# Reordering of GpSimd and ScalarE work in the B/C convolution phase (softplus tail, score evacuation, weight and tap splits), with semaphore set-up tidied

A Trainium2 kernel in raw Bass, reviewed for correctness before it was run.

## The reference

~~~python
import numpy as np
import jax
import jax.numpy as jnp
def _softmax(x, axis=-1):
    return jax.nn.softmax(x, axis=axis)
def _gelu(x):
    return jax.nn.gelu(x, approximate=True)
def _silu(x):
    return jax.nn.silu(x)
def _sigmoid(x):
    return jax.nn.sigmoid(x)
def _layernorm(x, axis=-1, eps=1e-05):
    m = jnp.mean(x, axis=axis, keepdims=True)
    v = jnp.var(x, axis=axis, keepdims=True)
    return (x - m) / jnp.sqrt(v + eps)
def _scatter_add(tgt, idx, src, axis=0):
    return tgt.at[idx].add(src)
def _segment_sum(src, seg, n):
    return jax.ops.segment_sum(src, seg, n)
kernel_name = 'mk_seq_postln_d1_jaxref_r8_635b28'
def setup_inputs(seed: int=0):
    np.random.seed(seed)
    _w = jnp.asarray
    def _L0_attn_setup():
        import jax, jax.numpy as jnp
        import numpy as np
        HID = 512
        NH = 128
        HD = 64
        DIN = NH * HD
        G = 8
        N = 128
        K = 4
        CS = 32
        EPS = 1e-05
        GROUP_SIZE = DIN // G
        CONV_DIM = DIN + 2 * G * N
        PROJ = DIN + CONV_DIM + NH
        def segment_sum(x):
            k = x.shape[-1]
            xe = jnp.broadcast_to(x[..., None], x.shape + (k,))
            xe = jnp.where(jnp.tril(jnp.ones((k, k), bool), -1), xe, 0.0)
            s = jnp.cumsum(xe, axis=-2)
            return jnp.where(jnp.tril(jnp.ones((k, k), bool), 0), s, -jnp.inf)
        key = jax.random.key(seed)
        ks = jax.random.split(key, 9)
        std = 0.02
        return {'hidden_states': jax.random.normal(ks[0], (2, 256, HID), jnp.float32), 'in_proj_w': jax.random.normal(ks[1], (PROJ, HID), jnp.float32) * std, 'conv_w': jax.random.normal(ks[2], (CONV_DIM, 1, K), jnp.float32) * 0.1, 'conv_b': jax.random.normal(ks[3], (CONV_DIM,), jnp.float32) * 0.01, 'dt_bias': jax.random.uniform(ks[4], (NH,), jnp.float32, -4.0, -2.0), 'A_log': jnp.log(jax.random.uniform(ks[5], (NH,), jnp.float32, 1.0, 16.0)), 'D': jnp.ones((NH,), jnp.float32), 'norm_w': jnp.ones((DIN,), jnp.float32), 'out_proj_w': jax.random.normal(ks[8], (HID, DIN), jnp.float32) * std}
    _L0_attn_in = _L0_attn_setup()
    def _L0_ffn_setup():
        import jax, jax.numpy as jnp
        import numpy as np
        H = 512
        I = 1376
        B, S = (4, 256)
        def _dequant(wq, scale):
            return wq.astype(jnp.float32) * scale[:, None]
        key = jax.random.key(seed)
        ks = jax.random.split(key, 7)
        x = jax.random.normal(ks[0], (B, S, H), dtype=jnp.float32)
        gate_wq = jax.random.randint(ks[1], (I, H), -127, 128, dtype=jnp.int32)
        up_wq = jax.random.randint(ks[2], (I, H), -127, 128, dtype=jnp.int32)
        down_wq = jax.random.randint(ks[3], (H, I), -127, 128, dtype=jnp.int32)
        gate_scale = jax.random.uniform(ks[4], (I,), dtype=jnp.float32) * 0.01 + 0.0001
        up_scale = jax.random.uniform(ks[5], (I,), dtype=jnp.float32) * 0.01 + 0.0001
        down_scale = jax.random.uniform(ks[6], (H,), dtype=jnp.float32) * 0.01 + 0.0001
        return {'x': x, 'gate_wq': gate_wq, 'gate_scale': gate_scale, 'up_wq': up_wq, 'up_scale': up_scale, 'down_wq': down_wq, 'down_scale': down_scale}
    _L0_ffn_in = _L0_ffn_setup()
    _d = {'L0_attn_hidden_states': _L0_attn_in['hidden_states'], 'L0_attn_in_proj_w': _L0_attn_in['in_proj_w'], 'L0_attn_conv_w': _L0_attn_in['conv_w'], 'L0_attn_conv_b': _L0_attn_in['conv_b'], 'L0_attn_dt_bias': _L0_attn_in['dt_bias'], 'L0_attn_A_log': _L0_attn_in['A_log'], 'L0_attn_D': _L0_attn_in['D'], 'L0_attn_norm_w': _L0_attn_in['norm_w'], 'L0_attn_out_proj_w': _L0_attn_in['out_proj_w'], 'L0_ffn_gate_wq': _L0_ffn_in['gate_wq'], 'L0_ffn_gate_scale': _L0_ffn_in['gate_scale'], 'L0_ffn_up_wq': _L0_ffn_in['up_wq'], 'L0_ffn_up_scale': _L0_ffn_in['up_scale'], 'L0_ffn_down_wq': _L0_ffn_in['down_wq'], 'L0_ffn_down_scale': _L0_ffn_in['down_scale']}
    _x0 = _d['L0_attn_hidden_states']
    _d['L0_attn_hidden_states'] = jax.random.normal(jax.random.fold_in(jax.random.key(seed), 1), (4, 256, 512), dtype=_x0.dtype)
    del _x0
    return _d
def reference(L0_attn_hidden_states, L0_attn_in_proj_w, L0_attn_conv_w, L0_attn_conv_b, L0_attn_dt_bias, L0_attn_A_log, L0_attn_D, L0_attn_norm_w, L0_attn_out_proj_w, L0_ffn_gate_wq, L0_ffn_gate_scale, L0_ffn_up_wq, L0_ffn_up_scale, L0_ffn_down_wq, L0_ffn_down_scale):
    def _L0_attn_ref(hidden_states, in_proj_w, conv_w, conv_b, dt_bias, A_log, D, norm_w, out_proj_w):
        import jax, jax.numpy as jnp
        import numpy as np
        HID = 512
        NH = 128
        HD = 64
        DIN = NH * HD
        G = 8
        N = 128
        K = 4
        CS = 32
        EPS = 1e-05
        GROUP_SIZE = DIN // G
        CONV_DIM = DIN + 2 * G * N
        PROJ = DIN + CONV_DIM + NH
        def segment_sum(x):
            k = x.shape[-1]
            xe = jnp.broadcast_to(x[..., None], x.shape + (k,))
            xe = jnp.where(jnp.tril(jnp.ones((k, k), bool), -1), xe, 0.0)
            s = jnp.cumsum(xe, axis=-2)
            return jnp.where(jnp.tril(jnp.ones((k, k), bool), 0), s, -jnp.inf)
        b, l, _ = hidden_states.shape
        zxbcdt = hidden_states @ in_proj_w.T
        gate = zxbcdt[..., :DIN]
        xBC = zxbcdt[..., DIN:DIN + CONV_DIM]
        dt = zxbcdt[..., DIN + CONV_DIM:]
        conv = jax.lax.conv_general_dilated(jnp.transpose(xBC, (0, 2, 1)), conv_w, (1,), [(K - 1, 0)], feature_group_count=CONV_DIM, dimension_numbers=('NCH', 'OIH', 'NCH'))
        xBC = jax.nn.silu(jnp.transpose(conv + conv_b[None, :, None], (0, 2, 1)))
        x = xBC[..., :DIN].reshape(b, l, NH, HD)
        B = xBC[..., DIN:DIN + G * N].reshape(b, l, G, N)
        C = xBC[..., DIN + G * N:].reshape(b, l, G, N)
        B = jnp.repeat(B, NH // G, axis=2)
        C = jnp.repeat(C, NH // G, axis=2)
        A = -jnp.exp(A_log)
        dt = jax.nn.softplus(dt + dt_bias)
        pad = (CS - l % CS) % CS
        def padl(t):
            return jnp.pad(t, [(0, 0), (0, pad)] + [(0, 0)] * (t.ndim - 2))
        D_res = D[None, None, :, None] * padl(x)
        xs = x * dt[..., None]
        Adt = A[None, None, :] * dt
        nc = (l + pad) // CS
        def chunk(t):
            return padl(t).reshape((b, nc, CS) + t.shape[2:])
        xs, B, C = (chunk(xs), chunk(B), chunk(C))
        Ac = jnp.transpose(chunk(Adt), (0, 3, 1, 2))
        A_cumsum = jnp.cumsum(Ac, axis=-1)
        L = jnp.exp(segment_sum(Ac))
        Gm = jnp.einsum('bcihn,bcjhn->bhcij', C, B)
        Y_diag = jnp.einsum('bhcij,bcjhd->bcihd', Gm * L, xs)
        decay_states = jnp.exp(A_cumsum[..., -1:] - A_cumsum)
        states = jnp.einsum('bckhn,bhck,bckhd->bchdn', B, decay_states, xs)
        A_tail = jnp.pad(A_cumsum[..., -1], ((0, 0), (0, 0), (1, 0)))
        decay_chunk = jnp.exp(segment_sum(A_tail))
        states = jnp.concatenate([jnp.zeros_like(states[:, :1]), states], axis=1)
        new_states = jnp.einsum('bhzc,bchdn->bzhdn', decay_chunk, states)
        states = new_states[:, :-1]
        state_decay = jnp.exp(A_cumsum)
        Y_off = jnp.einsum('bckhn,bchdn,bhck->bckhd', C, states, state_decay)
        y = (Y_diag + Y_off).reshape(b, l + pad, NH, HD) + D_res
        y = y[:, :l].reshape(b, l, DIN)
        y = y * jax.nn.silu(gate)
        yg = y.reshape(b, l, G, GROUP_SIZE)
        var = jnp.mean(yg * yg, axis=-1, keepdims=True)
        y = (yg * jax.lax.rsqrt(var + EPS)).reshape(b, l, DIN) * norm_w
        return y @ out_proj_w.T
    def _L0_ffn_ref(x, gate_wq, gate_scale, up_wq, up_scale, down_wq, down_scale):
        import jax, jax.numpy as jnp
        import numpy as np
        H = 512
        I = 1376
        B, S = (4, 256)
        def _dequant(wq, scale):
            return wq.astype(jnp.float32) * scale[:, None]
        gate_w = _dequant(gate_wq, gate_scale)
        up_w = _dequant(up_wq, up_scale)
        down_w = _dequant(down_wq, down_scale)
        g = jnp.einsum('bsh,ih->bsi', x, gate_w)
        u = jnp.einsum('bsh,ih->bsi', x, up_w)
        return jnp.einsum('bsi,hi->bsh', g * u, down_w)
    x = L0_attn_hidden_states
    x = _layernorm(x + _L0_attn_ref(x, L0_attn_in_proj_w, L0_attn_conv_w, L0_attn_conv_b, L0_attn_dt_bias, L0_attn_A_log, L0_attn_D, L0_attn_norm_w, L0_attn_out_proj_w), axis=-1)
    x = _layernorm(x + _L0_ffn_ref(x, L0_ffn_gate_wq, L0_ffn_gate_scale, L0_ffn_up_wq, L0_ffn_up_scale, L0_ffn_down_wq, L0_ffn_down_scale), axis=-1)
    return x
_drawn_inputs = setup_inputs
def setup_inputs(seed=0):
    import zlib
    import numpy as np
    out = dict(_drawn_inputs(seed))
    spreads = {'L0_attn_D': (1.0, 0.2), 'L0_attn_norm_w': (1.0, 0.2)}
    factors = {}
    for name, (base, spread) in spreads.items():
        noise = np.random.default_rng([zlib.crc32(name.encode()), seed]).standard_normal(out[name].shape)
        drawn = base * np.exp(spread * noise) if base else spread * noise
        out[name] = jnp.asarray(drawn.astype(out[name].dtype))
    for name, factor in factors.items():
        out[name] = (out[name] * factor).astype(out[name].dtype)
    return out
~~~

## The kernel before

This version passed the check below.

Parts that the change does not touch are left out, as marked.

~~~python
from contextlib import ExitStack
import numpy as np
import concourse.bass as bass
from concourse import mybir
P = 128
F32, F32R, BF16, I32 = mybir.dt.float32, mybir.dt.float32r, mybir.dt.bfloat16, mybir.dt.int32
ALU = mybir.AluOpType
ACT = mybir.ActivationFunctionType
AX = mybir.AxisListType
BATCH, L, HID = 4, 256, 512
TOK = BATCH * L
NH, HD, NG, NST = 128, 64, 8, 128
DIN = NH * HD
TAPS = 4
EPS = 1e-5
KC = HID // P
TT = TOK // P
NBLK = DIN // P
GB = NBLK // NG
HALF = TOK // 2
SC = L + P
FFN = 1376
FB = -(-FFN // P)
LATE = 8
MASKED = -1.0e30
MG = 4
FIRST = 1
def seq_of(s):
    return 4 * s - 2
def build(nc, hid_t, hid_n, dt_pack, bc_pack, in_pack, out_pack, gu_pack, down_pack, ffn_scale,
          down_scale, s_const, v_const, causal, ident_in, out):
    g_scratch = nc.dram_tensor("g_scratch", [NG, P, BATCH * SC], F32).ap()
    cum_scratch = nc.dram_tensor("cum_scratch", [3, NH, TOK], BF16).ap()
    with ExitStack() as ctx:
        def sb(name, shape, dt=F32):
            return ctx.enter_context(nc.sbuf_tensor(name, shape, dt))
        def sem(name):
            return ctx.enter_context(nc.semaphore(name))
# ... lines 39 to 83 left out
        ip = ctx.enter_context(nc.psum_tensor("ip", [P, 2, 512], F32))
        tr = ctx.enter_context(nc.psum_tensor("tr", [P, 2, 512], F32))
        df = ctx.enter_context(nc.psum_tensor("df", [P, 2, 512], F32))
        yp = ctx.enter_context(nc.psum_tensor("yp", [P, 2, 512], F32))
        SS = 448
        x_in, c_in, acc_in, g_in = [sem(f"x_in{c}") for c in range(KC)], sem("c_in"), sem("acc_in"), sem("g_in")
        raw_in = [sem("raw_in_even"), sem("raw_in_odd")]
        wo_in = [sem("wo_in_even"), sem("wo_in_odd")]
        sv_in = [sem("sv_in0"), sem("sv_in1")]
        g_stored = [sem("g_stored_even"), sem("g_stored_odd")]
        cum_stored, out_stored = sem("cum_stored"), sem("out_stored")
        pool_const, x_hi_done, x_lo_done = sem("pool_const"), sem("x_hi_done"), sem("x_lo_done")
        w_hi_done, w_lo_done, prm_done = sem("w_hi_done"), sem("w_lo_done"), sem("prm_done")
        wo_scaled = sem("wo_scaled")
        wo_hi_done, wo_lo_done = sem("wo_hi_done"), sem("wo_lo_done")
        ip_done, ip_free = sem("ip_done"), sem("ip_free")
        dt_pool = sem("dt_pool")
        dt_act, dt_dve, dt_ready, parts_done = sem("dt_act"), sem("dt_dve"), sem("dt_ready"), sem("parts_done")
        tap0_done, conv_done, tanh_done, silu_done = sem("tap0_done"), sem("conv_done"), sem("tanh_done"), sem("silu_done")
        gtanh_done = sem("gtanh_done")
        g_mm, g_evac, g_masked = sem("g_mm"), sem("g_evac"), sem("g_masked")
        tr_done, tr_free = sem("tr_done"), sem("tr_free")
        diff_done, exp_done, m_done, diag_done = sem("diff_done"), sem("exp_done"), sem("m_done"), sem("diag_done")
        y_free, y_mul = sem("y_free"), sem("y_mul")
        yhi_done, ylo_done, yt_used = sem("yhi_done"), sem("ylo_done"), sem("yt_used")
        sq_done, red_done, ss_done, ms_done, inv_done = (sem(n) for n in ("sq_done", "red_done", "ss_done", "ms_done", "inv_done"))
        out_done, out_free = sem("out_done"), sem("out_free")
        stat_done, aggr_done, normed = sem("stat_done"), sem("aggr_done"), sem("normed")
        ln_step, ln_var, ln_inv, ln_out = sem("ln_step"), sem("ln_var"), sem("ln_inv"), sem("ln_out")
        fsc_done, dsc_in = sem("fsc_done"), sem("dsc_in")
        xt_done, xt_hi, xt_lo = sem("xt_done"), sem("xt_hi"), sem("xt_lo")
        f_raw_in, fd_raw_in = [sem("f_raw_in_even"), sem("f_raw_in_odd")], [sem("fd_raw_in_even"), sem("fd_raw_in_odd")]
        f_hi, f_lo, fd_hi, fd_lo = sem("f_hi"), sem("f_lo"), sem("fd_hi"), sem("fd_lo")
        fg_done, fu_done, fg_evac, fh_done = sem("fg_done"), sem("fu_done"), sem("fg_evac"), sem("fh_done")
        h_hi, h_lo, h_used, fo_done, fo_free, fo_step = (sem(n) for n in ("h_hi", "h_lo", "h_used", "fo_done", "fo_free", "fo_step"))
        def late_down(n):
            return x_hi[:, n - LATE, 0:HID], x_lo[:, n - LATE, 0:HID]
        block = ctx.enter_context(nc.Block())
        def r(ap):
            return ap.bitcast(F32R)
        def bc_bank(j):
            return (ip if j < 2 else yp)[:, j % 2, :]
        def bc_act(par):
            return x_act if par else g_act
        def chunk_tile(c):
            return c // 2, 4 * (c % 2)
        @block.sync
        def _(sp):
            sp.dma_start(w_raw[:, 0, 0:HID], dt_pack[:, 0:HID]).then_inc(raw_in[0], 16)
            for c in range(KC):
                sp.dma_start(x_raw[:, c, :], hid_t[:, c, :]).then_inc(x_in[c], 16)
            sp.dma_start(w_raw[:, 1, :], bc_pack[0]).then_inc(raw_in[1], 16)
            sp.dma_start(dtp[:, :], dt_pack[:, HID:HID + 2]).then_inc(c_in, 16)
# ... lines 137 to 157 left out
            load_bc(3, 1)
            with sp.Fori(2, 4) as pair:
                for par in range(2):
                    load_bc(pair * 2 + par, par)
# ... lines 162 to 188 left out
            def one(k, par, ahead=2):
                if ahead >= 2:
                    load_in(k + 2, 1 - par)
                if ahead >= 1:
                    load_out(k + 1, 1 - par)
                    for q in range(2):
                        sp.wait_ge(diff_done, k * 8 + 4 * (q + 1))
                        load_sv(k + 1, q)
            with sp.Fori(0, NG - 1) as g:
                with sp.Fori(0, GB // 2) as pair:
                    for par in range(2):
                        one(g * GB + pair * 2 + par, par)
                sp.wait_ge(m_done, (g + 1) * (8 * GB))
                sp.dma_start(g_sb[:, :, :], g_scratch[g + 1]).then_inc(g_in, 16)
            with sp.Fori(0, GB // 2 - 1) as pair:
                for par in range(2):
                    one(pair * 2 + (par + (NG - 1) * GB), par)
            one(NBLK - 2, 0, ahead=1)
            def load_gu(n, par):
                if isinstance(n, int) and n < 2:
                    sp.wait_ge(w_lo_done, NBLK + 9)
                else:
                    sp.wait_ge(f_lo, n - 1)
                sp.dma_start(w_raw[:, par, 0:1024].bitcast(I32), gu_pack[n]).then_inc(f_raw_in[par], 16)
            def load_down(n, par):
                if isinstance(n, int) and n == 0:
                    sp.wait_ge(wo_lo_done, 2 + 2 * NBLK)
                    sp.wait_ge(y_free, 2 + 2 * NBLK)
                    sp.wait_ge(wo_hi_done, NBLK)
                elif isinstance(n, int) and n == 1:
                    pass
                else:
# ... lines 221 to 225 left out
            load_down(1, 1)
            with sp.Fori(1, LATE // 2) as pair:
                for par in range(2):
                    load_gu(pair * 2 + par, par)
                    load_down(pair * 2 + par, par)
            for n in range(LATE, FB):
                load_gu(n, n % 2)
                load_down(n, n % 2)
            sp.wait_ge(red_done, NG * TT + 1)
            sp.dma_start(dsc, down_scale.broadcast_to([P, HID])).then_inc(dsc_in, 16)
            def store_out(t):
                sp.wait_ge(normed, t + (TT + 1))
                sp.dma_start(out[:, t, :], acc[:, t, :]).then_inc(out_stored, 16)
            with sp.Fori(0, TT) as t:
                store_out(t)
            sp.wait_ge(out_stored, 16 * TT)
        @block.gpsimd
        def _(pool):
            pool.memset(ones[:, :], 1.0).then_inc(pool_const, 1)
            pool.memset(scan_ones, 1.0).then_inc(pool_const, 1)
            pool.memset(neg_half[:, :], -0.5).then_inc(pool_const, 1)
            def split_lo(s, par, cols, taps):
                if taps:
                    pool.wait_ge(ip_free, (s - 1) * 4 - 2)
# ... lines 250 to 254 left out
                                       ALU.mult).then_inc(prm_done, 1)
            def inverse_std(n):
                t = n % TT
                pool.wait_ge(ln_var, n + 1)
                pool.tensor_tensor(std_inv[:, t:t + 1], var[:, t:t + 1], neg_half[:, t:t + 1],
                                   ALU.pow).then_inc(ln_inv, 1)
            def mask_g(g, par):
                m = mask[:, :].rearrange("p (a c) -> p a c", a=3)
                for b in range(BATCH):
                    pool.wait_ge(g_evac, g * 4 + (b + 3))
                    o = g_stage[:, par, b, :].rearrange("p (a c) -> p a c", a=3)
                    pool.tensor_tensor(o, o, m, ALU.mult).then_inc(g_masked, 1)
            pool.wait_ge(w_hi_done, 1)
            pool.tensor_tensor(r(w_lo[:, 0, 0:HID]), w_raw[:, 0, 0:HID], w_hi[:, 0, 0:HID],
                               ALU.subtract).then_inc(w_lo_done, 1)
            pool.sem_inc(prm_done, 1)
            pool.sem_inc(wo_lo_done, 2)
            pool.sem_inc(y_mul, FIRST)
            pool.wait_ge(w_hi_done, 2)
            pool.tensor_tensor(r(w_lo[:, 1, :]), w_raw[:, 1, 0:1024], w_hi[:, 1, :], ALU.subtract).then_inc(w_lo_done, 1)
            pool.tensor_scalar(prm[:, 1, :], w_raw[:, 1, 1024:1034], 0.5, None, ALU.mult).then_inc(prm_done, 1)
            split_lo(2, 0, 1024, 10)
            split_lo(3, 1, 1024, 10)
            mask_g(0, 0)
            with pool.Fori(2, 4) as pair:
                for par in range(2):
                    split_lo(pair * 2 + par, par, 1024, 10)
                    mask_g(pair * 2 + (par - 3), 1 - par)
            split_lo(8, 0, 1024, 10)
            pool.wait_ge(dt_dve, 7)
            pool.tensor_tensor(dt_l[:, :], dt_l[:, :], dt_t[:, :], ALU.mult).then_inc(dt_pool, 1)
            pool.wait_ge(dt_pool, 1)
            pool.tensor_tensor(dt_l[:, :], dt_l[:, :], dt_e[:, :], ALU.mult).then_inc(dt_pool, 1)
            pool.wait_ge(dt_pool, 2)
            pool.tensor_tensor(dt_l[:, :], dt_l[:, :], dt_relu[:, :], ALU.add).then_inc(dt_ready, 1)
            pool.wait_ge(dt_ready, 1)
            pool.tensor_scalar(dt_t[:, :], dt_l[:, :], rate[:, 0:1], -1.0, ALU.mult, ALU.mult).then_inc(dt_pool, 1)
            mask_g(5, 1)
            split_lo(9, 1, 1024, 5)
            mask_g(6, 0)
            split_lo(10, 0, 1024, 5)
            mask_g(7, 1)
            def inverse_roots(g, final=False):
                for t in range(TT):
                    pool.wait_ge(ms_done, g * TT + (t + 2))
                    pool.tensor_tensor(inv[:, t:t + 1], ms[:, t:t + 1], neg_half[:, t:t + 1],
                                       ALU.pow).then_inc(inv_done, 1)
                    if final:
                        inverse_std(t)
            def gated(k, q, par, kk, g):
                o = slice(q * HALF, (q + 1) * HALF)
                pool.wait_ge(ylo_done, g * (2 * TT) + 1)
                pool.wait_ge(ip_free, k * 4 + (37 + q))
                pool.wait_ge(y_free, k * 2 + (q + 3))
                pool.tensor_tensor(y_sb[:, bass.ds(kk, 1), o], x_act[:, par, o].unsqueeze(1),
                                   g_act[:, par, o].unsqueeze(1), ALU.mult).then_inc(y_mul, 1)
            def one(k, par, kk, g, ahead=True):
                pool.wait_ge(wo_hi_done, k + 1)
                pool.tensor_tensor(r(wo_lo[:, bass.ds(kk, 1), :]), wo_raw[:, par, 0:HID].unsqueeze(1),
                                   wo_hi[:, bass.ds(kk, 1), :], ALU.subtract).then_inc(wo_lo_done, 2)
                if ahead:
                    split_lo(k + 11, 1 - par, 1024, 5)
                gated(k, 0, par, kk, g)
                gated(k, 1, par, kk, g)
            for par in range(2):
                pool.wait_ge(g_stored[par], 16 * NG // 2)
            with pool.Fori(0, NG - 1) as g:
                with pool.Fori(0, GB // 2) as pair:
                    for par in range(2):
                        one(g * GB + pair * 2 + par, par, pair * 2 + par, g)
                inverse_roots(g)
            with pool.Fori(0, GB // 2 - 1) as pair:
                for par in range(2):
                    one(pair * 2 + ((NG - 1) * GB + par), par, pair * 2 + par, NG - 1)
# ... lines 329 to 334 left out
        def _(act):
            act.sem_inc(exp_done, 2)
            act.sem_inc(g_evac, 2)
            act.sem_inc(fg_evac, FIRST)
            act.wait_ge(raw_in[0], 16)
            act.copy(r(w_hi[:, 0, 0:HID]), w_raw[:, 0, 0:HID]).then_inc(w_hi_done, 1)
# ... lines 341 to 348 left out
            act.copy(r(w_hi[:, 1, :]), w_raw[:, 1, 0:1024]).then_inc(w_hi_done, 1)
            act.wait_ge(c_in, 16 * 8)
            act.activation(rate[:, :], dtp[:, 1:2], ACT.Exp).then_inc(dt_act, 1)
            for q in range(2):
                act.wait_ge(ip_done, q + 1)
                act.activation(dt_e[:, q * HALF:(q + 1) * HALF], ip[:, q, :], ACT.Abs,
                               bias=dtp[:, 0:1]).then_inc(dt_act, 1)
            act.wait_ge(dt_act, 3)
            act.activation(dt_e[:, :], dt_e[:, :], ACT.Exp, scale=-1.0).then_inc(dt_act, 1)
            def tap0(seq, c, bank, buf, col, par):
                act.wait_ge(ip_done, seq + 1)
                act.wait_ge(silu_done, c + 1)
                act.activation(xc[:, buf, :], bank, ACT.Identity, bias=prm[:, par, col + 4:col + 5],
                               scale=prm[:, par, col + 3:col + 4]).then_inc(tap0_done, 1)
            def tanh(seq, buf, dst):
                act.wait_ge(ip_free, seq + 1)
                act.activation(dst, xc[:, buf, :], ACT.Tanh).then_inc(tanh_done, 1)
            def stage_g(g, par, b, first=False):
                act.wait_ge(g_mm, g * 4 + (b + 1))
                if b == 0 and not first:
                    act.wait_ge(g_stored[par], (g - par) * 8)
                act.copy(g_stage[:, par, b, :], df[:, b % 2, 0:SC]).then_inc(g_evac, 1)
            def conv_bc(s, par, stage=0):
                for j in range(1, 5):
                    if j < 4:
                        tap0(s * 4 + (j - 2), s * 4 + (j - 4), bc_bank(j), j % 2, 5 * (j // 2), par)
                    else:
                        act.wait_ge(prm_done, s + 2)
                        tap0(s * 4 + 2, s * 4, bc_bank(0), 0, 0, 1 - par)
                    if stage and 2 <= j < 4:
                        stage_g(s - 2, par, j - 2, first=(stage == 1))
                    i = j - 1
                    tanh(s * 4 + (i - 2), i % 2, bc_act(par)[:, i // 2, (i % 2) * HALF:(i % 2 + 1) * HALF])
                split_hi(s + 2, par)
                if stage:
                    stage_g(s - 2, par, 2)
                    stage_g(s - 2, par, 3)
            split_hi(2, 0)
            act.wait_ge(prm_done, 2)
            tap0(2, 0, bc_bank(0), 0, 0, 1)
            conv_bc(1, 1)
            act.wait_ge(dt_act, 4)
            act.activation(dt_l[:, :], dt_e[:, :], ACT.Ln, bias=ones[:, 0:1]).then_inc(dt_act, 1)
            conv_bc(2, 0, stage=1)
            conv_bc(3, 1, stage=1)
            with act.Fori(2, 4) as pair:
                for par in range(2):
                    conv_bc(pair * 2 + par, par, stage=2)
            conv_bc(8, 0, stage=2)
            def gate_tanh(k, q, par):
                act.wait_ge(ip_done, k * 4 + (37 + q))
                act.activation(g_act[:, par, q * HALF:(q + 1) * HALF], ip[:, q, :], ACT.Tanh,
                               scale=0.5).then_inc(gtanh_done, 1)
            def x_tap0(k, q, par):
                tap0(k * 4 + (34 + q), k * 2 + (32 + q), ip[:, q, :], q, 0, 1 - par)
            def x_tanh(k, q, par):
                tanh(k * 4 + (34 + q), q, x_act[:, par, q * HALF:(q + 1) * HALF])
            x_tap0(0, 1, 0)
            stage_g(7, 1, 0)
            x_tanh(0, 0, 0)
            stage_g(7, 1, 1)
            x_tanh(0, 1, 0)
            stage_g(7, 1, 2)
            stage_g(7, 1, 3)
            gate_tanh(0, 0, 0)
            gate_tanh(0, 1, 0)
# ... lines 415 to 420 left out
            def y_hi(g, c):
                t, b0 = chunk_tile(c)
                act.wait_ge(y_mul, g * (2 * GB) + (2 * GB + (t >= TT // 2)))
                act.wait_ge(yt_used if c % 2 == 0 else out_done, g * TT + (t + 1))
                act.copy(r(yt_hi[:, c % 2, :, :]), y_sb[:, b0:b0 + 4, t * P:(t + 1) * P]).then_inc(yhi_done, 1)
            def one(k, par, kk, g, ahead=2, last=False):
# ... lines 427 to 435 left out
                act.wait_ge(wo_scaled, k + 1)
                act.wait_ge(out_done, g * TT + 1)
                act.copy(r(wo_hi[:, bass.ds(kk, 1), :]), wo_raw[:, par, 0:HID].unsqueeze(1)).then_inc(wo_hi_done, 1)
                if ahead:
# ... lines 440 to 456 left out
            def burst(g, final=False):
                def square(t):
                    act.wait_ge(red_done, g * TT + (t + 1))
                    act.activation(sq[:, :, :], y_sb[:, :, t * P:(t + 1) * P], ACT.Square).then_inc(sq_done, 1)
                square(0)
# ... lines 462 to 464 left out
                for t in range(TT):
                    if t + 1 < TT:
                        y_hi(g, 2 * t + 2)
                        square(t + 1)
                        y_hi(g, 2 * t + 3)
                    if final and t >= 2:
                        turned_hi(t - 2)
            def gu_hi(n, par):
                act.wait_ge(f_raw_in[par], (n - par) * 8 + 16)
                if isinstance(n, int) and n < 2:
                    act.wait_ge(ip_done, seq_of(NBLK + 9))
                else:
                    act.wait_ge(fu_done, n * 2 - 2)
                act.copy(r(w_hi[:, par, :]), w_raw[:, par, 0:1024].bitcast(I32)).then_inc(f_hi, 1)
            def turned_hi(t):
                act.wait_ge(xt_done, t + 1)
                act.copy(r(x_hi[:, :, t * P:(t + 1) * P]),
                         tr[:, t % 2, :].rearrange("p (k t) -> p k t", k=KC)).then_inc(xt_hi, 1)
            with act.Fori(0, NG - 1) as g:
                with act.Fori(0, GB // 2 - 1) as pair:
                    for par in range(2):
                        one(g * GB + pair * 2 + par, par, pair * 2 + par, g)
                one(g * GB + (GB - 2), 0, GB - 2, g)
                one(g * GB + (GB - 1), 1, GB - 1, g, last=True)
                burst(g)
            with act.Fori(0, GB // 2 - 1) as pair:
                for par in range(2):
                    one(pair * 2 + ((NG - 1) * GB + par), par, pair * 2 + par, NG - 1)
# ... lines 493 to 498 left out
            def gate_out(n, q):
                act.wait_ge(fg_done, n * 2 + (q + 1))
                act.wait_ge(fh_done, n * 2 + (q + 1))
                act.copy(xc[:, 0, :], ip[:, 0, :]).then_inc(fg_evac, 1)
            turned_hi(TT - 2)
            gate_out(0, 0)
            turned_hi(TT - 1)
            act.wait_ge(out_done, NG * TT + 1)
            down_hi(0, 0, wo_hi[:, 0, :])
            down_hi(1, 1, wo_hi[:, 1, :])
            gate_out(0, 1)
            with act.Fori(1, LATE // 2) as pair:
                for par in range(2):
                    n = pair * 2 + par
# ... lines 513 to 521 left out
            def h_split(t, c, par):
                nb = min(4, FB - 4 * c)
                if c == 1 and not (isinstance(t, int) and t == 0):
                    act.wait_ge(fo_done, t)
                elif c == 2 or not (isinstance(t, int) and t == 0):
                    act.wait_ge(h_used, t * 2 + c // 2)
                act.copy(r(yt_hi[:, par, 0:nb, :]), h_sb[:, 4 * c:4 * c + nb, bass.ts(t, P)]).then_inc(h_hi, 1)
            act.wait_ge(fh_done, 2 * LATE + 1)
            h_split(0, 0, 0)
            h_split(0, 1, 1)
            act.wait_ge(fu_done, 2 * FB - 1)
            down_hi(LATE, 0, late_down(LATE)[0])
            down_hi(LATE + 1, 1, late_down(LATE + 1)[0])
            gate_out(FB - 1, 1)
            act.wait_ge(fh_done, 2 * FB + 1)
            h_split(0, 2, 0)
            down_hi(LATE + 2, 0, late_down(LATE + 2)[0])
            for c in range(3):
                h_split(1, c, (1 + c) % 2)
            with act.Fori(1, TT // 2) as pair:
                for i in range(6):
                    h_split(pair * 2 + i // 3, i % 3, i % 2)
        @block.vector
        def _(dve):
            dve.sem_inc(silu_done, 2)
            dve.sem_inc(y_free, 2)
            dve.sem_inc(out_free, 2)
            for done in (ylo_done, ms_done, red_done, fh_done):
                dve.sem_inc(done, FIRST)
            for c in range(KC):
                dve.wait_ge(x_hi_done, c + 1)
                dve.tensor_tensor(r(x_lo[:, c, :]), x_raw[:, c, :], x_hi[:, c, :], ALU.subtract).then_inc(x_lo_done, 1)
            dve.wait_ge(c_in, 16 * 8)
            for q in range(2):
                dve.wait_ge(ip_done, q + 1)
                dve.wait_ge(dt_act, q + 2)
                dve.tensor_scalar(dt_relu[:, q * HALF:(q + 1) * HALF], ip[:, q, :], dtp[:, 0:1], 0.0,
                                  ALU.add, ALU.max).then_inc(ip_free, 1)
            def tap(c, s, bank, buf, col, par):
                o = xc[:, buf, :].rearrange("p (b t) -> p b t", b=2)
                i = bank.rearrange("p (b t) -> p b t", b=2)
                if s == 1:
                    dve.wait_ge(tap0_done, c + 1)
                else:
                    dve.wait_ge(conv_done, c * 2 + (s - 1))
                dve.scalar_tensor_tensor(o[:, :, s:], i[:, :, :L - s], prm[:, par, col + 3 - s:col + 4 - s],
                                         o[:, :, s:], ALU.mult,
                                         ALU.add).then_inc(conv_done if s < TAPS - 1 else ip_free, 1)
            def silu(c, buf, dst):
                dve.wait_ge(tanh_done, c + 1)
                dve.scalar_tensor_tensor(dst, dst, 1.0, xc[:, buf, :], ALU.add, ALU.mult).then_inc(silu_done, 1)
            def last_silu(s, par):
                silu(s * 4 - 1, 1, bc_act(par)[:, 1, HALF:TOK])
            def conv_bc(s, par, first=False, reciprocals=False):
                for j in range(4):
                    if reciprocals:
# ... lines 578 to 582 left out
                    if j >= 1:
                        i = j - 1
                        silu(s * 4 + (i - 4), i % 2, bc_act(par)[:, i // 2, (i % 2) * HALF:(i % 2 + 1) * HALF])
                    elif not first:
                        last_silu(s - 1, 1 - par)
                    for back in (2, 3):
                        tap(s * 4 + (j - 4), back, bc_bank(j), j % 2, 5 * (j // 2), par)
            conv_bc(1, 1, first=True)
            conv_bc(2, 0)
            dve.wait_ge(dt_act, 4)
# ... lines 593 to 598 left out
            conv_bc(3, 1, reciprocals=True)
            with dve.Fori(2, 4) as pair:
                for par in range(2):
                    conv_bc(pair * 2 + par, par)
# ... lines 603 to 690 left out
            def burst(g, final=False):
                def rest(c):
                    t, b0 = chunk_tile(c)
                    dve.wait_ge(yhi_done, g * (2 * TT) + (c + 1))
                    dve.tensor_tensor(r(yt_lo[:, c % 2, :, :]), y_sb[:, b0:b0 + 4, t * P:(t + 1) * P],
                                      yt_hi[:, c % 2, :, :], ALU.subtract).then_inc(ylo_done, 1)
                def sum_squares(t):
                    dve.wait_ge(sq_done, g * TT + (t + 1))
                    dve.wait_ge(ss_done, g * TT + (t + 1))
                    dve.tensor_reduce(red[:, :], sq[:, :, :].rearrange("p k t -> p t k"), AX.X,
                                      ALU.add).then_inc(red_done, 1)
                rest(0)
                rest(1)
# ... lines 704 to 712 left out
                for t in range(TT):
                    dve.wait_ge(ss_done, g * TT + (t + 2))
                    dve.tensor_scalar(ms[:, t:t + 1], df[:, 0, SS + t:SS + t + 1], 1.0 / (GB * P), 4 * EPS,
                                      ALU.mult, ALU.add).then_inc(ms_done, 1)
                    if t + 1 < TT:
                        rest(2 * t + 2)
                        sum_squares(t + 1)
                    dve.wait_ge(out_done, g * TT + (t + 2))
                    dve.wait_ge(inv_done, g * TT + (t + 1))
                    dve.scalar_tensor_tensor(acc[:, t, :], ip[:, t % 2, :], inv[:, t:t + 1], acc[:, t, :],
# ... lines 723 to 731 left out
            def moments(n):
# ... lines 733 to 736 left out
                dve.wait_ge(aggr_done, n + 1)
                dve.tensor_scalar(var[:, t:t + 1], mv[:, t, 1:2], EPS, None, ALU.add).then_inc(ln_var, 1)
            def normalize(n):
                t = n % TT
                dve.wait_ge(ln_inv, n + 1)
                dve.tensor_scalar(acc[:, t, :], acc[:, t, :], mv[:, t, 0:1], std_inv[:, t:t + 1], ALU.subtract,
                                  ALU.mult).then_inc(normed, 1)
# ... lines 744 to 752 left out
            dve.wait_ge(acc_in, 16)
            with dve.Fori(0, NG - 1) as g:
                with dve.Fori(0, GB // 2 - 1) as pair:
                    for par in range(2):
                        one(g * GB + pair * 2 + par, par, g)
                one(g * GB + (GB - 2), 0, g)
                one(g * GB + (GB - 1), 1, g, last=True)
                burst(g)
            with dve.Fori(0, GB // 2 - 1) as pair:
                for par in range(2):
                    one(pair * 2 + ((NG - 1) * GB + par), par, NG - 1)
# ... lines 764 to 772 left out
            def times_up(n, q):
                dve.wait_ge(fg_evac, n * 2 + (q + 2))
                dve.wait_ge(fu_done, n * 2 + (q + 1))
                dve.scalar_tensor_tensor(h_sb[:, bass.ds(n, 1), q * HALF:(q + 1) * HALF], ip[:, 1, :].unsqueeze(1),
                                         fsc[:, 0, bass.ds(n, 1)], xc[:, 0, :].unsqueeze(1), ALU.mult,
                                         ALU.mult).then_inc(fh_done, 1)
            dve.tensor_tensor(fsc[:, 0, :], fsc[:, 0, :], fsc[:, 1, :], ALU.mult).then_inc(fsc_done, 1)
            turned_lo(TT - 2)
# ... lines 781 to 785 left out
            times_up(0, 1)
            with dve.Fori(1, LATE // 2) as pair:
                for par in range(2):
                    n = pair * 2 + par
# ... lines 790 to 798 left out
            def h_rest(t, c, par):
                nb = min(4, FB - 4 * c)
                dve.wait_ge(h_hi, t * 3 + (c + 1))
                dve.tensor_tensor(r(yt_lo[:, par, 0:nb, :]), h_sb[:, 4 * c:4 * c + nb, bass.ts(t, P)],
                                  yt_hi[:, par, 0:nb, :], ALU.subtract).then_inc(h_lo, 1)
            dve.wait_ge(fh_done, 2 * LATE + 1)
            h_rest(0, 0, 0)
            h_rest(0, 1, 1)
            down_lo(LATE, 0, *late_down(LATE)[::-1])
            down_lo(LATE + 1, 1, *late_down(LATE + 1)[::-1])
            times_up(FB - 1, 1)
            dve.wait_ge(fh_done, 2 * FB + 1)
            dve.sem_inc(fo_free, 2)
            h_rest(0, 2, 0)
            down_lo(LATE + 2, 0, *late_down(LATE + 2)[::-1])
            for t in range(TT):
                if t + 1 < TT:
                    h_rest(t + 1, 0, (t + 1) % 2)
                    h_rest(t + 1, 1, t % 2)
                dve.wait_ge(fo_done, t + 1)
                if t == 0:
                    dve.wait_ge(dsc_in, 16)
                dve.tensor_tensor(xc[:, 0, :], ip[:, t % 2, :], dsc, ALU.mult).then_inc(fo_free, 1)
                dve.wait_ge(fo_free, t + 3)
                dve.tensor_tensor(acc[:, t, :], acc[:, t, :], xc[:, 0, :], ALU.add).then_inc(fo_step, 1)
                if t + 1 < TT:
                    h_rest(t + 1, 2, (t + 1) % 2)
                dve.wait_ge(fo_step, t + 1)
                moments(TT + t)
                normalize(TT + t)
        @block.tensor
        def _(pe):
            pe.sem_inc(diag_done, 2)
            for done in (out_done, yt_used, ss_done):
                pe.sem_inc(done, FIRST)
            def project(par, part, q, bank):
                n = 0
                for c in range(KC):
                    at = part * HID + c * P
                    for w, x in ((w_hi, x_hi), (w_hi, x_lo), (w_lo, x_hi)):
                        last = pe.matmul(bank, r(w[:, par, at:at + P]), r(x[:, c, q * HALF:(q + 1) * HALF]),
                                         start=(n == 0), stop=(n == 3 * KC - 1))
                        n += 1
                return last
            def unit(s, par, j):
                if j == 0:
                    pe.wait_ge(w_lo_done, s + 1)
                pe.wait_ge(ip_free, s * 4 + (j - 3))
                project(par, j // 2, j % 2, ip[:, j % 2, :]).then_inc(ip_done, 1)
            def bc_unit(s, par, j):
                if j == 0:
                    pe.wait_ge(w_lo_done, s + 1)
                pe.wait_ge(ip_free, s * 4 + (j - 5))
                project(par, j // 2, j % 2, bc_bank(j)).then_inc(ip_done, 1)
            for q in range(2):
                for i, (w, x) in enumerate(((w_hi, x_hi), (w_lo, x_hi), (w_hi, x_lo))):
                    for c in range(KC):
                        if q == 0 and i == 0:
                            pe.wait_ge(x_hi_done, c + 1)
                        if q == 0 and i == 1 and c == 0:
                            pe.wait_ge(w_lo_done, 1)
                        if q == 0 and i == 2:
                            pe.wait_ge(x_lo_done, c + 1)
                        last = pe.matmul(ip[:, q, :], r(w[:, 0, c * P:(c + 1) * P]), r(x[:, c, q * HALF:(q + 1) * HALF]),
                                         start=(i == 0 and c == 0), stop=(i == 2 and c == KC - 1))
                last.then_inc(ip_done, 1)
            pe.wait_ge(w_lo_done, 2)
# ... lines 866 to 878 left out
            def step(g, par, of):
# ... lines 880 to 886 left out
                group_scores(g, par, 3)
            with pe.Fori(0, NG // 2 - 1) as pair:
                for par in range(2):
                    step(pair * 2 + par, par, bc_unit)
# ... lines 891 to 931 left out
            def one(k, par, g, ahead=True):
                pe.wait_ge(ms_done, g * TT + 1)
                for b in range(BATCH):
                    differences(k, b)
# ... lines 936 to 951 left out
            def burst(g, read, final=False):
                pe.wait_ge(wo_lo_done, g * (2 * GB) + (2 * GB + 2))
                for c in range(2 * TT):
                    t, b0 = chunk_tile(c)
                    if c == 0:
                        pe.wait_ge(ip_free, read if final else read - 1)
                        pe.wait_ge(yhi_done, g * (2 * TT) + 1)
                    elif c == 2 and not final:
                        pe.wait_ge(ip_free, read)
                    if c > 0:
                        pe.wait_ge(ylo_done, g * (2 * TT) + (c + 2))
                    if c % 2 == 0 and t >= 2:
                        pe.wait_ge(out_free, g * TT + (t + 1))
                    if c % 2 == 1:
                        pe.wait_ge(red_done, g * TT + (t + 2))
                        pe.wait_ge(ms_done, g * TT + (t + 1))
                        pe.matmul(df[:, 0, SS + t:SS + t + 1], red[:, :], ones[:, 0:1], start=True,
                                  stop=True).then_inc(ss_done, 1)
                    parts = [(i, n) for n in range(3) for i in range(4)] if c == 0 else [(i, n) for i in range(4) for n in range(3)]
                    for i, n in parts:
                        if c == 0 and (i, n) == (0, 2):
                            pe.wait_ge(ylo_done, g * (2 * TT) + 2)
                        y, w = ((yt_hi, wo_hi), (yt_hi, wo_lo), (yt_lo, wo_hi))[n]
                        last = pe.matmul(ip[:, t % 2, :], r(y[:, c % 2, i, :]), r(w[:, b0 + i, :]),
                                         start=(c % 2 == 0 and (i, n) == (0, 0)), stop=(c % 2 == 1 and (i, n) == (3, 2)))
                    last.then_inc(yt_used if c % 2 == 0 else out_done, 1)
                    if final and c % 2 == 1 and t >= 1:
                        turn_normed(t - 1)
# ... lines 980 to 990 left out
            def gate_up(n, par):
                pe.wait_ge(f_lo, n + 1)
                for q in range(2):
                    pe.wait_ge(fg_evac, n * 2 + (q + 1))
                    project(par, 0, q, ip[:, 0, :]).then_inc(fg_done, 1)
                    pe.wait_ge(fh_done, n * 2 + (q + 1))
                    project(par, 1, q, ip[:, 1, :]).then_inc(fu_done, 1)
            pe.wait_ge(f_lo, 1)
# ... lines 999 to 1006 left out
            project(0, 0, 1, ip[:, 0, :]).then_inc(fg_done, 1)
            pe.wait_ge(fh_done, 2)
            project(0, 1, 1, ip[:, 1, :]).then_inc(fu_done, 1)
            gate_up(1, 1)
# ... lines 1011 to 1013 left out
            gate_up(FB - 1, 0)
            pe.wait_ge(fh_done, 2 * FB + 1)
            def down(t, half):
                pe.wait_ge(fo_free, t + 1)
# ... lines 1018 to 1046 left out
def kernel(**inputs):
# ... lines 1048 to 1074 left out
    arrays = {
# ... lines 1076 to 1081 left out
        "s_const": _np.tile(s_rows, (1, 4)).astype(bf16).reshape(P, 2, 2, L),
        "v_const": _np.tile(v_rows, (1, 4)).astype(bf16).reshape(P, 2, 2, L),
# ... lines 1084 to 1088 left out
    for name in arrays:
        arrays[name] = _np.ascontiguousarray(arrays[name])
        args.append(nc.dram_tensor(name, arrays[name].shape, _mybir.dt.from_np(arrays[name].dtype),
                                   kind="ExternalInput").ap())
    args.append(nc.dram_tensor("out", (P, TT, HID), _mybir.dt.float32, kind="ExternalOutput").ap())
# ... lines 1094 to 1098 left out
~~~

## The change

The softplus tail that produces `dt_l` and `dt_t` moves ahead on GpSimd: it now runs after the split of block 4 instead of after block 8. The remaining mask and split work is regrouped into one loop that keeps its order. On ScalarE, the score evacuations `stage_g` for batches 0 and 1 run before the tap of the same step, so TensorE gets its `df` banks back sooner. Two unused semaphores are dropped, and the initial credits are written out one by one.

~~~diff
--- before.py
+++ after.py
@@ -108,9 +108,9 @@
         yhi_done, ylo_done, yt_used = sem("yhi_done"), sem("ylo_done"), sem("yt_used")
         sq_done, red_done, ss_done, ms_done, inv_done = (sem(n) for n in ("sq_done", "red_done", "ss_done", "ms_done", "inv_done"))
         out_done, out_free = sem("out_done"), sem("out_free")
         stat_done, aggr_done, normed = sem("stat_done"), sem("aggr_done"), sem("normed")
-        ln_step, ln_var, ln_inv, ln_out = sem("ln_step"), sem("ln_var"), sem("ln_inv"), sem("ln_out")
+        ln_var, ln_inv = sem("ln_var"), sem("ln_inv")
         fsc_done, dsc_in = sem("fsc_done"), sem("dsc_in")
         xt_done, xt_hi, xt_lo = sem("xt_done"), sem("xt_hi"), sem("xt_lo")
         f_raw_in, fd_raw_in = [sem("f_raw_in_even"), sem("f_raw_in_odd")], [sem("fd_raw_in_even"), sem("fd_raw_in_odd")]
         f_hi, f_lo, fd_hi, fd_lo = sem("f_hi"), sem("f_lo"), sem("fd_hi"), sem("fd_lo")
@@ -275,21 +275,21 @@
             pool.tensor_scalar(prm[:, 1, :], w_raw[:, 1, 1024:1034], 0.5, None, ALU.mult).then_inc(prm_done, 1)
             split_lo(2, 0, 1024, 10)
             split_lo(3, 1, 1024, 10)
             mask_g(0, 0)
-            with pool.Fori(2, 4) as pair:
-                for par in range(2):
-                    split_lo(pair * 2 + par, par, 1024, 10)
-                    mask_g(pair * 2 + (par - 3), 1 - par)
-            split_lo(8, 0, 1024, 10)
+            split_lo(4, 0, 1024, 10)
             pool.wait_ge(dt_dve, 7)
             pool.tensor_tensor(dt_l[:, :], dt_l[:, :], dt_t[:, :], ALU.mult).then_inc(dt_pool, 1)
             pool.wait_ge(dt_pool, 1)
             pool.tensor_tensor(dt_l[:, :], dt_l[:, :], dt_e[:, :], ALU.mult).then_inc(dt_pool, 1)
             pool.wait_ge(dt_pool, 2)
             pool.tensor_tensor(dt_l[:, :], dt_l[:, :], dt_relu[:, :], ALU.add).then_inc(dt_ready, 1)
             pool.wait_ge(dt_ready, 1)
             pool.tensor_scalar(dt_t[:, :], dt_l[:, :], rate[:, 0:1], -1.0, ALU.mult, ALU.mult).then_inc(dt_pool, 1)
+            with pool.Fori(2, 4) as pair:
+                for par in range(2):
+                    mask_g(pair * 2 + (par - 3), 1 - par)
+                    split_lo(pair * 2 + (par + 1), 1 - par, 1024, 10)
             mask_g(5, 1)
             split_lo(9, 1, 1024, 5)
             mask_g(6, 0)
             split_lo(10, 0, 1024, 5)
@@ -369,15 +369,15 @@
                     act.wait_ge(g_stored[par], (g - par) * 8)
                 act.copy(g_stage[:, par, b, :], df[:, b % 2, 0:SC]).then_inc(g_evac, 1)
             def conv_bc(s, par, stage=0):
                 for j in range(1, 5):
+                    if stage and 2 <= j < 4:
+                        stage_g(s - 2, par, j - 2, first=(stage == 1))
                     if j < 4:
                         tap0(s * 4 + (j - 2), s * 4 + (j - 4), bc_bank(j), j % 2, 5 * (j // 2), par)
                     else:
                         act.wait_ge(prm_done, s + 2)
                         tap0(s * 4 + 2, s * 4, bc_bank(0), 0, 0, 1 - par)
-                    if stage and 2 <= j < 4:
-                        stage_g(s - 2, par, j - 2, first=(stage == 1))
                     i = j - 1
                     tanh(s * 4 + (i - 2), i % 2, bc_act(par)[:, i // 2, (i % 2) * HALF:(i % 2 + 1) * HALF])
                 split_hi(s + 2, par)
                 if stage:
@@ -545,10 +545,12 @@
         def _(dve):
             dve.sem_inc(silu_done, 2)
             dve.sem_inc(y_free, 2)
             dve.sem_inc(out_free, 2)
-            for done in (ylo_done, ms_done, red_done, fh_done):
-                dve.sem_inc(done, FIRST)
+            dve.sem_inc(ylo_done, FIRST)
+            dve.sem_inc(ms_done, FIRST)
+            dve.sem_inc(red_done, FIRST)
+            dve.sem_inc(fh_done, FIRST)
             for c in range(KC):
                 dve.wait_ge(x_hi_done, c + 1)
                 dve.tensor_tensor(r(x_lo[:, c, :]), x_raw[:, c, :], x_hi[:, c, :], ALU.subtract).then_inc(x_lo_done, 1)
             dve.wait_ge(c_in, 16 * 8)
@@ -828,10 +830,11 @@
                 normalize(TT + t)
         @block.tensor
         def _(pe):
             pe.sem_inc(diag_done, 2)
-            for done in (out_done, yt_used, ss_done):
-                pe.sem_inc(done, FIRST)
+            pe.sem_inc(out_done, FIRST)
+            pe.sem_inc(yt_used, FIRST)
+            pe.sem_inc(ss_done, FIRST)
             def project(par, part, q, bank):
                 n = 0
                 for c in range(KC):
                     at = part * HID + c * P
~~~

## The check

The check is the build for the chip, then a run in the instruction-level simulator with its race detector on. The run must end, and the outputs must be finite and agree with the reference within bounds. The ways it can end:

A. it passes
B. a data race: two accesses to the same memory (SBUF, PSUM or DRAM) that nothing orders, a PSUM bank conflict among them
C. a semaphore race: a wait that different increments can meet, or an increment or clear that is not ordered with a wait and can change what the wait sees
D. deadlock or hang: instructions wait on each other for ever, whether the build finds the cycle, the simulator stops, or the run times out
E. NaN or inf turns up in an output or on the way
F. wrong values: finite, but they differ from the reference by more than the check allows
G. a read of memory that was never written or still holds another tile's data, or an access out of bounds
H. the build refuses the kernel: no space, an operand or instruction that the hardware rules do not allow, or a check of the builder such as low-precision accumulation
I. the chip stops the program with an error

## The review, before the run

**GpSimd sequence.** Before: lo2, lo3, mask0, [lo4, mask1, lo5, mask2, lo6, mask3, lo7, mask4], lo8, dt, mask5. After: lo2, lo3, mask0, lo4, dt, then the loop.
- With `mask_g(pair * 2 + (par - 3), 1 - par)` and `split_lo(pair * 2 + (par + 1), 1 - par, 1024, 10)`, pairs 2 and 3 give mask1/lo5, mask2/lo6, mask3/lo7, mask4/lo8.
- Parities are 1, 0, 1, 0 for both calls, and lo8 keeps its 10 tap columns.
- Increments of `w_lo_done`, `prm_done` and `g_masked` are unchanged in number and order. Only dt moves.

**Is dt ordered after its producers?** The first op reads `dt_l`, which ScalarE's Ln writes, while the explicit wait is only `dt_dve` at 7.
- `w_hi_done` is 1 for dt, 2 for block 1, 3 from `split_hi(2, 0)` and 4 from `conv_bc(1, 1)`. Ln follows, and `conv_bc(2, 0)` then makes it 5.
- `split_lo(4)` has to wait for that 5, which is after Ln.
- `mask_g(0)` also waits for `g_evac` at 6, again after Ln. This is the same kind of ordering the old placement relied on.
- `dt_e`, `dt_relu` and `rate` are older still.
- Steps inside dt are separated by `dt_pool` and `dt_ready` waits. Each step waits for the one before it, so they suffice.

**Can dt block GpSimd for ever?** mask1 and lo5 now stand behind `pool.wait_ge(dt_dve, 7)`.
- The visible sites are the block after `dve.wait_ge(dt_act, 4)` and `conv_bc(3, 1, reciprocals=True)`. Three preparatory ops plus one reciprocal per `j` would give 7.
- VectorE's block 3 needs taps and projections of block 3, hence lo3. ScalarE's last tap in `conv_bc(3)` needs `prm_done` at 5, which is lo4. Both precede dt.
- Block 3 does not need lo5 or mask1. On ScalarE, `conv_bc(4)` waits for lo5 (`prm_done` 6) and `stage_g(3, 1, 0)` waits for mask1 (`g_stored[1]` 16, in `conv_bc(5)`).
- No cycle, provided the seventh increment lies in block 3. The increment lines are not shown, so this place deserves the least trust.

**ScalarE order.** `stage_g(s - 2, par, 0)` now precedes the tap of unit (s,2), and batch 1 precedes unit (s,3).
- It waits for `g_mm`, so TensorE must reach that score without needing tap (s,2).
- `bc_unit(s+1, 2)` needs `ip_free` of (s,2). VectorE gives that only after silu (s,1), which needs tanh (s,1). Tanh (s,1) already came after the evacuation in the old order.
- TensorE therefore already issued the score before that unit, since otherwise the passing version would have hung.
- Units (s+1,0) and (s+1,1) need only tap (s,1) and tanh (s,0), both done at `j == 1`.
- The same argument holds for batch 1 with tap (s,3) and tanh (s,2), and for block 8, where `unit` has the tighter wait.
- The early `g_stored` wait depends on mask(s-4), which no tap of block s feeds.

**Buffers.**
- `df` banks alternate by `b % 2`, and evacuation order is kept, so `g_evac` counts mean the same.
- `xc` reuse is still guarded by `silu_done`, and VectorE's tap still waits for `tap0_done`, so ScalarE and VectorE stay apart on a projection bank.
- The rewrite of B/C activations by tanh follows the previous block's four `g_mm` waits.
- `prm` and `w_lo` are still guarded by `ip_free` at `(s - 1) * 4 - 2`, for example 10 for lo4.
- `dt_l` and `dt_t` were already live before the move, so no alias can be newly trampled. Their readers wait for `dt_ready` or `dt_pool`.

**Set-up.** The unrolled `sem_inc` lines issue the same seven credits in the same order. `ln_step` and `ln_out` appear in no shown line. A use in a left-out line would stop the build with a name error, but the layer norm is fully covered by `stat_done`, `aggr_done`, `ln_var`, `ln_inv` and `normed`.

**Numerics.** No operand, dtype or accumulation order changes.

Chances: A 89, B 3, C 1, D 4, E 0.5, F 1, G 0.5, H 1, I 0.

Forecast: A

## The result

The version passed the check.

## Which parts matter

Each of these was run through the same check:

- the change without its part at lines 112 to 112 (from `ln_step, ln_var, ln_inv, ln_out = sem("ln_step"), sem("ln_var"), sem("`) of the kernel before: passed the check
- the change without its part at lines 279 to 283 (from `with pool.Fori(2, 4) as pair:`) of the kernel before: failed with a data race ("RaceCondition: Single-core race (core 0) / READ(work) without proper synchronization with prior op WRITE(work) which is Activation instruction #90, but this READ is only synchronized with Activation instructions through #87. / Prior Instruction I-1242 : ACT TensorCopy wait:S[g_stored_odd]>=R[Activation_tmp_1174] out=[dt.float32@work_set+1536:[[12288, 128], [1, 384]]] in=[dt.float32@df_set:[[1024, 128], [1, 384]]]  update:S[g_evac]++1")
- the change without its part at lines 549 to 833 (from `for done in (ylo_done, ms_done, red_done, fh_done):`) of the kernel before: passed the check

## Why

**GpSimd order.** The change cuts the old loop and `split_lo(8, 0, 1024, 10)`, puts `split_lo(4, 0, 1024, 10)` before the softplus tail, and adds a new loop after it.
- Pairs 2 and 3 with `mask_g(pair * 2 + (par - 3), 1 - par)` and `split_lo(pair * 2 + (par + 1), 1 - par, 1024, 10)` give mask 1, split 5, mask 2, split 6, mask 3, split 7, mask 4, split 8.
- Each call appears once, in the old relative order and with the parity of its number. `g_masked`, `w_lo_done` and `prm_done` therefore count as before.
- Passing `par` where `1 - par` stands would use the other slot. That is not run.

**The run that failed.** Leaving out the part at lines 279 to 283 gave a data race. The race fits a program in which the old loop was back and the new loop was still there. This is inferred, because the program itself is not printed.
- ScalarE's instructions count out as 48 before its loop: 1 for `w_hi` block 0, 4 in the left-out lines (taken as one `x_hi` copy per chunk), 1 for `w_hi` block 1, 4 for `rate`, the two `Abs` halves of `dt_e` and `Exp`, 2 before `conv_bc(1, 1)`, 9 in it, 1 for `Ln`, and 13 each for blocks 2 and 3.
- Blocks 4 to 6 add 39, so #87 is the last evacuation of group 4. #88 is a tap, #89 a tanh, and #90 is `stage_g(5, 1, 0)`.
- The tool text agrees: #90 waits on `g_stored_odd`, reads `df` from its start and writes at offset 1536, which is 4 × 384, where parity 1 begins if `g_stage` starts the tensor.
- The first old loop ends its masks with group 4, which orders GpSimd after #87. A repeated mask of group 1 would then wait for `g_evac` at 7, long since reached, and read parity 1 with nothing ordering it after #90.
- The legitimate mask of group 5 waits for 23, which covers #90. The message does not name the reading engine, so the repeated mask is the best fit and not a printed fact.

**Softplus tail.** Its first operation reads `dt_l`, which ScalarE's `Ln` writes.
- One order comes from `mask_g(0, 0)`: it waits for `g_evac` at 3 to 6, and with two initial credits the first group 0 evacuation gives 3. Those evacuations are in `conv_bc(2, 0, stage=1)`, after `Ln`.
- VectorE's share is covered by `pool.wait_ge(dt_dve, 7)`.
- That wait seems to order the tail after `Ln` as well: the `dt_dve` increments, which stand in left-out lines, appear to follow VectorE's `conv_bc(2, 0)`, whose `silu` calls wait for tanh results that ScalarE issues after `Ln`. A tail placed before `mask_g(0, 0)` would lose the first ordering and rest on this one. That is not run.
- The run ended, so `dt_dve` reaches 7 without needing mask 1 or split 5.

**ScalarE order.** `stage_g` for batches 0 and 1 now precedes the tap of its step.
- A cycle through its `g_mm` wait would need TensorE to hold the score back until that tap. Unit (s+1, 2) needs `ip_free` from unit (s, 2), whose later taps on VectorE come after the `silu` of (s, 1). That needs a tanh which already followed the evacuation in the old order.
- So TensorE issued the score before that unit in the old version too.
- The count waits in `mask_g` still fit, because the order among evacuations is unchanged.

**Set-up.** Keeping the four old semaphores, or keeping the credit loops, both passed. Those parts are neutral.

**Not settled.** The ScalarE reordering was not run with the old GpSimd order, nor the new GpSimd order without it. No timing is shown.

## On a chip

No run on a chip is shown, so neither its result nor any gain in speed is known. The PSUM skill page says that two engines on one bank and quadrant at once raise an error on the chip, so the moved `df` evacuations rest on the `g_mm` and `g_evac` counts holding there as they did in the simulator.

## The review in hindsight

The forecast was right. Two steps decided it. One was unrolling both GpSimd loops with numbers, which showed the same masks and splits, once each, with only the softplus tail moved. The other was asking for each moved wait whether its producer still needs something behind it, which argued the ScalarE reordering free of deadlock and reduced the early `dt_dve` wait to the question where its seventh increment lies.

The review found the `Ln` ordering through `mask_g(0)` even though no explicit wait names it. It said openly that the seventh `dt_dve` increment stood in lines it could not read.

Some statements go beyond the printed code, among them that `split_lo(4)` waits for `w_hi_done` at 5 and that the readers of `dt_l` and `dt_t` on other engines wait for `dt_ready` or `dt_pool`. Those waits are in left-out lines. The passing run bears the conclusion out, but the text does not show those steps.

## What to carry to other kernels

When a loop is moved, expand the old and the new version into flat lists and check that each call appears exactly once, with the same slot parity. The removal and the insertion are one edit: the run without the part that takes out the old loop raced, which fits a repeated call whose count wait was met long before and so did not order it after the later write. When work moves earlier, look for orderings it had through a neighbour's wait and not through one of its own, as the softplus tail has one through `mask_g(0, 0)`.
